# A change to a kernel

A Trainium2 kernel in raw Bass. Each change is traced through the code before it is run; then its result is given, and at the end why.

## The inputs

The reference program's inputs, by name, type and shape:

~~~text
L0_attn_x: float32 [8, 512, 256]
L0_attn_Wq: float32 [256, 256]
L0_attn_Wk: float32 [256, 256]
L0_attn_Wv: float32 [256, 256]
L0_ffn_gate_w: float32 [16, 256]
L0_ffn_w1: float32 [16, 256, 1024]
L0_ffn_w2: float32 [16, 1024, 256]
L1_attn_in_proj_w: float32 [1024, 256]
L1_attn_conv1d_w: float32 [512, 4]
L1_attn_conv1d_b: float32 [512]
L1_attn_x_proj_w: float32 [48, 512]
L1_attn_dt_proj_w: float32 [512, 16]
L1_attn_dt_proj_b: float32 [512]
L1_attn_A_log: float32 [512, 16]
L1_attn_D_param: float32 [512]
L1_attn_out_proj_w: float32 [256, 512]
L1_ffn_weight: float32 [256, 256]
L1_ffn_bias: float32 [256]
~~~

## The kernel

This version passes the check below. Parts that the changes do not touch are left out, as marked.

~~~python
from contextlib import ExitStack
import concourse.bass as bass
from concourse import mybir
F32 = mybir.dt.float32
BF16 = mybir.dt.bfloat16
I32 = mybir.dt.int32
U32 = mybir.dt.uint32
ALU = mybir.AluOpType
ACT = mybir.ActivationFunctionType
AX = mybir.AxisListType
P = 128
BATCH, SEQ, DM = 8, 512, 256
TT = SEQ // P
NT = BATCH * TT
KD = DM // P
# ... lines 16 to 26 left out
DC = DI // P
NS = 16
DTR = 16
TAPS = 4
NG = 4
# ... lines 32 to 39 left out
def scatter(nc, io, sb, t):
    nc.gpsimd.indirect_dma_start(io["dispatch"], bass.IndirectOffsetOnAxis(sb["slot"][:, t:t + 1].bitcast(U32), 0),
                                 sb["xn"][:, t, :], None, bounds_check=SLOTS - 1, oob_is_err=False).then_inc(sb["scattered"], 16)
def route_block(nc, io, sb):
    with ExitStack() as ctx:
# ... lines 45 to 86 left out
        xn_ready = sem("xn_ready1")
        xn_kept = sem("xn_kept1")
        xt_done = sem("xt_done1")
# ... lines 90 to 101 left out
        with nc.Block() as block:
# ... lines 103 to 122 left out
            def _(dve):
# ... lines 124 to 136 left out
                def normalise(b, par):
# ... lines 138 to 142 left out
                    n.then_inc(xn_ready, 1)
# ... lines 144 to 208 left out
            def _(pool):
                nc.gpsimd.memset(zeros[:, :], 0.0).then_inc(zeros_set, 1)
                nc.gpsimd.memset(sb["xn"][:, NT:, :], 0.0)
# ... lines 212 to 229 left out
            def _(act):
# ... lines 231 to 235 left out
                def pair(i):
                    for par in range(2):
                        for k in range(KD):
                            act.wait_ge(xt_done, i * (2 * KD) + (par * KD + k + 1))
                            nc.scalar.activation(xn_t[:, par, k, :], xt_ps[:, par, k, :], ACT.Copy).then_inc(xt_copied, 1)
                        nc.scalar.activation(sb["xn"][:, bass.ds(i * (2 * TT) + par * TT, TT), :], xn_cur[:, par, :, :],
# ... lines 242 to 256 left out
            def _(pe):
                pe.wait_ge(const_loaded, 64)
                def turn(b, par):
                    pe.wait_ge(xn_ready, b + 1)
                    for k in range(KD):
                        for t in range(TT):
                            m = nc.tensor.transpose(xt_ps[:, par, k, t * P:(t + 1) * P], xn_cur[:, par, t, k * P:(k + 1) * P],
                                                    sb["ident"][:, :])
                        m.then_inc(xt_done, 1)
# ... lines 266 to 280 left out
                turn(0, 0)
                with pe.Fori(0, BATCH // 2 - 1) as i:
                    for par in range(2):
                        turn(i * 2 + (par + 1), 1 - par)
                        project(par, i * (2 * KD) + (par + 1) * KD)
                count(0)
                turn(BATCH - 1, 1)
# ... lines 288 to 290 left out
def attend_block(nc, io, sb):
    with ExitStack() as ctx:
# ... lines 293 to 324 left out
        ps = ctx.enter_context(nc.psum_tensor("ps2", [P, 8, SEQ], F32))
# ... lines 326 to 328 left out
        xt_done = sem("xt_done2")
# ... lines 330 to 378 left out
        with nc.Block() as block:
# ... lines 380 to 443 left out
            def _(pool):
# ... lines 445 to 456 left out
                with pool.Fori(0, BATCH) as b:
                    for g in range(GROUPS):
# ... lines 459 to 469 left out
                        if g == 1:
                            pool.wait_ge(xt_done, (b + 1) * KD)
                            nc.gpsimd.tensor_copy(xn_cur[:, :, :], sb["xn"][:, bass.ds(b * TT + TT, TT), :]).then_inc(xn_copied, 1)
# ... lines 473 to 476 left out
            def _(act):
                def copy_turned(b):
                    for k in range(KD):
                        act.wait_ge(xt_done, b * KD + k + 1)
                        nc.scalar.activation(xn_t[:, k, :], ps[:, S0 + k, :], ACT.Copy).then_inc(xt_copied, 1)
                nc.scalar.activation(xn_cur[:, :, :], sb["xn"][:, 0:TT, :], ACT.Copy).then_inc(xn_copied, 1)
                copy_turned(0)
                with act.Fori(0, BATCH) as b:
# ... lines 485 to 504 left out
                    for n in range(ALL):
# ... lines 506 to 514 left out
                        if n in TURN_AT:
                            take_maxima(TURN_AT.index(n) + 1)
                    take_values(GROUPS - 1)
            @block.vector
            def _(dve):
# ... lines 520 to 543 left out
                with dve.Fori(0, BATCH) as b:
# ... lines 545 to 549 left out
                    def finish(g):
                        dve.wait_ge(o_turned, b * GROUPS + g + 1)
                        o = ps[:, TURN, :].rearrange("p (t h d) -> p t h d", t=TT, d=VW)
                        nc.vector.reciprocal(inv[:, :, :], o[:, :, :, HD])
                        dve.drain()
                        for t in range(TT):
                            r = nc.vector.tensor_tensor(
                                att[:, t, g * GH * HD:(g + 1) * GH * HD].rearrange("p (h d) -> p h d", d=HD),
                                o[:, t, :, 0:HD], inv[:, t, :].unsqueeze(2).broadcast_to([P, GH, HD]), ALU.mult)
                        r.then_inc(o_scaled, 1)
                        dve.drain()
                    take_expert(0)
                    for n in range(ALL):
# ... lines 563 to 572 left out
                        if n == 3 * STEPS + 2:
                            finish(0)
                    finish(1)
                    rope(b + 1, 0)
                    finish(2)
                    finish(3)
                    rope(b + 1, 1)
            @block.tensor
            def _(pe):
# ... lines 582 to 584 left out
                def turn_tokens(b):
                    pe.wait_ge(xn_copied, b + 1)
                    for k in range(KD):
# ... lines 588 to 590 left out
                        x.then_inc(xt_done, 1)
# ... lines 592 to 611 left out
                with pe.Fori(0, BATCH) as b:
# ... lines 613 to 706 left out
                    for n in range(ALL):
# ... lines 708 to 719 left out
                        if n + 1 in TURN_AT:
                            turn_maxima(TURN_AT.index(n + 1) + 1)
# ... lines 722 to 724 left out
                        elif n in PROJECT_AT:
                            project(b + 1, PROJECT_AT.index(n))
# ... lines 727 to 731 left out
def mix_block(nc, io, sb):
    with ExitStack() as ctx:
# ... lines 734 to 745 left out
        d_diag = buf("d_diag", [P, DC, P])
# ... lines 747 to 759 left out
        xn = buf("xn3", [P, TT, DM])
# ... lines 761 to 775 left out
        ps = ctx.enter_context(nc.psum_tensor("ps3", [P, 8, SEQ], F32))
# ... lines 777 to 790 left out
        rstd_ready = sem("rstd_ready3")
        xn_ready = sem("xn_ready3")
        res_ready = sem("res_ready")
        xt_done = sem("xt_done3")
# ... lines 795 to 803 left out
        dt_taken = sem("dt_taken")
        log_ready = sem("log_ready")
        delta_ready = sem("delta_ready")
        z_done = sem("z_done")
        z_taken = sem("z_taken")
        sz_ready = sem("sz_ready")
        bc_done = sem("bc_done")
        bc_ready = sem("bc_ready")
        decay_ready = sem("decay_ready")
        drive_ready = sem("drive_ready")
        state_ready = sem("state_ready")
        read_ready = sem("read_ready")
        summed = sem("summed")
        y_ready = sem("y_ready")
        quant_ready = sem("quant_ready")
        quant_turned = sem("quant_turned")
        quant_copied = sem("quant_copied")
        out_done = sem("out_done")
        out_ready = sem("out_ready")
        out_stored = sem("out_stored")
        CONSTS = 11
        PIECES = NS // NG * DC
        UNITS = PIECES
        HALVES = 2
        def run(eng, step):
            step(0, lambda K, k: k, True, False)
            with eng.Fori(0, (BATCH - 2) // 2) as i:
                step(1, lambda K, k: i * (2 * K) + (K + k), False, False)
                step(0, lambda K, k: i * (2 * K) + (2 * K + k), False, False)
            step(1, lambda K, k: (BATCH - 1) * K + k, False, True)
        def after(at):
            return lambda K, k: at(K, K + k)
        def before(at):
            return lambda K, k: at(K, k - K)
        FIRST = lambda K, k: k
        FINAL = lambda K, k: (BATCH - 1) * K + k
        def quantise(dve, k, tiles):
            cols = tiles * DM
            t = xn[:, 0:tiles, :]
            blk = t.rearrange("p t (n c) -> p (t n) c", c=QB)
            n = tiles * NBLK
            halves = t.rearrange("p (h t) c -> p h (t c)", h=2)
            scr = x_pad[:, 0:2, TAPS - 1:TAPS - 1 + cols // 2]
            amax, rec = absmax[:, 0:n], inv_scale[:, 0:n]
            wide = [P, n, QB]
            if k:
                dve.drain()
            if k == 0:
                nc.vector.tensor_reduce(amax, blk, AX.X, ALU.max, apply_absolute_value=True)
            elif k == 1:
                nc.vector.tensor_scalar(amax, amax, 1.0 / GRID_MAX, 1e-30, ALU.mult, ALU.max)
            elif k == 2:
                nc.vector.reciprocal(rec, amax)
            elif k == 3:
                nc.vector.tensor_tensor(blk, blk, rec.unsqueeze(2).broadcast_to(wide), ALU.mult)
            elif k == 4:
                nc.vector.tensor_scalar(scr.bitcast(I32), halves.bitcast(I32), 0x7F800000, None, ALU.bitwise_and)
            elif k == 5:
                nc.vector.tensor_scalar(scr, scr, 1.0, 4.0, ALU.max, ALU.min)
            elif k == 6:
                nc.vector.scalar_tensor_tensor(halves, scr, -2.0 ** -22, halves, ALU.mult, ALU.add)
            elif k == 7:
                nc.vector.scalar_tensor_tensor(halves, scr, 1.5 * 2.0 ** 20, halves, ALU.mult, ALU.add)
            elif k == 8:
                nc.vector.scalar_tensor_tensor(halves, scr, -1.5 * 2.0 ** 20, halves, ALU.mult, ALU.add)
# ... lines 869 to 874 stand in the diff
                for dst, src in ((in_w[:, :, :], io["in_proj_t"].rearrange("(k p) c -> p k c", p=P)),
                                 (conv_w[:, :, :], io["conv_w"]), (conv_b[:, :, :], io["conv_b"]),
                                 (x_w[:, :, :], io["x_proj_t"]), (dt_w[:, :], io["dt_proj_t"]), (dt_b[:, :, :], io["dt_b"]),
                                 (a_neg[:, :, :], io["a_log"]), (d_par[:, :, :], io["d_param"]), (out_w[:, :, :], io["out_proj_t"]),
                                 (xn[:, 0:2, :], io["fw"].rearrange("(t p) c -> p t c", p=P)),
                                 (bias[:, :], io["fbias"].broadcast_to([P, DM]))):
                    sp.dma_start(dst, src).then_inc(const_loaded, 16)
                sp.dma_start(x2[:, :, :], io["x1"][0]).then_inc(x1_loaded, 16)
                def load(b, src):
                    sp.wait_ge(xn_ready, b(1, 1))
                    sp.wait_ge(res_ready, b(1, 1))
                    sp.dma_start(x2[:, :, :], src).then_inc(x1_loaded, 16)
                def store(b, par, dst):
                    sp.wait_ge(out_ready, b(HALVES, HALVES))
                    sp.dma_start(dst.rearrange("(t p) c -> p t c", p=P), res[:, par, :, :]).then_inc(out_stored, 16)
                at = lambda b: lambda K, k: b * K + k
                load(FIRST, io["x1"][1])
                load(at(1), io["x1"][2])
                pairs = (BATCH - 3) // 2
                later = io["x1"][3:3 + 2 * pairs].rearrange("(i j) p t d -> i j p t d", j=2)
                outs = io["out"].rearrange("(i j) s d -> i j s d", j=2)
                with sp.Fori(0, pairs) as i:
                    for j in range(2):
                        store(lambda K, k: i * (2 * K) + (j * K + k), j, outs[i, j])
                        load(lambda K, k: i * (2 * K) + ((2 + j) * K + k), later[i, j])
                for b in range(2 * pairs, BATCH):
                    store(at(b), b % 2, io["out"][b])
                    if b + 3 < BATCH:
                        load(at(b + 2), io["x1"][b + 3])
                sp.wait_ge(out_stored, BATCH * 16)
            @block.gpsimd
            def _(pool):
                def gather(f, first):
                    if not first:
                        pool.wait_ge(x2_ready, f(1, 0))
                    nc.gpsimd.tensor_copy(slot_cur[:, :], sb["slot"][:, bass.ds(f(TT, 0), TT)])
                    nc.gpsimd.tensor_copy(gate_cur[:, :], sb["gate"][:, bass.ds(f(TT, 0), TT)]).then_inc(slot_ready, 1)
                    pool.drain()
                    for t in range(TT):
                        nc.gpsimd.indirect_dma_start(e_rows[:, t, :], None, io["expert_out"],
                                                     bass.IndirectOffsetOnAxis(slot_cur[:, t:t + 1].bitcast(U32), 0)).then_inc(e_gathered, 16)
                def root(f):
                    pool.wait_ge(var_ready, f(1, 1))
                    nc.gpsimd.tensor_tensor(rstd[:, :], rstd[:, :], neg_half[:, :], ALU.pow).then_inc(rstd_ready, 1)
                def add_bias(f, par, stored):
                    if stored:
                        pool.wait_ge(out_stored, f(16, -16))
                    pool.wait_ge(x2_ready, f(1, 1))
                    nc.gpsimd.tensor_tensor(res[:, par, :, :], x2[:, :, :], bias[:, :].unsqueeze(1).broadcast_to([P, TT, DM]),
                                            ALU.add).then_inc(res_ready, 1)
                def scale_input(f, par):
                    pool.wait_ge(delta_ready, f(1, 1))
                    nc.gpsimd.tensor_tensor(du[:, par, :, :], delta[:, par, :, :], u[:, :, :], ALU.mult)
                    pool.drain()
                def step(par, at, first, last):
                    f = after(at)
                    for n in range(PIECES):
                        g, c = n // DC, n % DC
                        if c == 0:
                            pool.wait_ge(bc_ready, at(UNITS, 4 * g + 2))
                        if n >= 4 or not first:
                            pool.wait_ge(summed, at(PIECES, n - 3))
                        nc.gpsimd.tensor_tensor(work[:, n % 4, :, :], bc[:, g % 2, 0, :, :],
                                                du[:, par, c, :].unsqueeze(1).broadcast_to([P, NG, SEQ]), ALU.mult).then_inc(drive_ready, 1)
                        if last:
# ... lines 940 to 946 stand in the diff
                        elif n == 15:
                            scale_input(f, 1 - par)
                gather(FIRST, True)
                nc.gpsimd.memset(neg_half[:, :], -0.5)
                pool.drain()
                nc.gpsimd.memset(x_pad[:, :, 0:TAPS - 1], 0.0)
                pool.drain()
                nc.gpsimd.memset(decay[:, :, :, 0:1], 0.0).then_inc(set_up, 1)
                pool.wait_ge(const_loaded, CONSTS * 16)
                root(FIRST)
                add_bias(FIRST, 0, False)
                scale_input(FIRST, 0)
                run(pool, step)
            @block.scalar
            def _(act):
                act.wait_ge(const_loaded, CONSTS * 16)
                nc.scalar.activation(a_neg[:, :, :], a_neg[:, :, :], ACT.Exp)
                act.drain()
                nc.scalar.activation(a_neg[:, :, :], a_neg[:, :, :], ACT.Copy, scale=-1.0).then_inc(a_ready, 1)
                for c in range(DC):
                    e = nc.scalar.activation(d_diag[:, c, :], sb["ident"][:, :], ACT.Copy, scale=d_par[:, c, :])
                e.then_inc(diag_ready, 1)
                for k in range(KD):
                    act.wait_ge(w_turned, k + 1)
                    nc.scalar.activation(fw_t[:, k, :], ps[:, TURN + k, 0:DM], ACT.Copy).then_inc(w_copied, 1)
                act.wait_ge(set_up, 1)
                act.drain()
                def copy_turned(f, par):
                    for k in range(KD):
                        act.wait_ge(xt_done, f(KD, k + 1))
                        nc.scalar.activation(xn_t[:, par, k, :], ps[:, TURN + k, :], ACT.Copy).then_inc(xt_copied, 1)
                def take_x(f, c):
                    act.wait_ge(in_done, f(DC, c + 1))
                    bank = ps[:, TURN + c % 2, :]
                    nc.scalar.activation(x_pad[:, c, TAPS - 1:], bank, ACT.Copy)
                    nc.scalar.activation(u[:, c, :], bank, ACT.Identity, scale=conv_w[:, c, TAPS - 1:TAPS],
                                         bias=conv_b[:, c, :]).then_inc(in_taken, 1)
                def silu_u(f):
                    act.wait_ge(conv_done, f(DC, DC))
                    nc.scalar.activation(u[:, :, :], u[:, :, :], ACT.Silu).then_inc(u_ready, 1)
                def copy_dt(f):
                    act.wait_ge(xp_done, f(1, 1))
                    nc.scalar.activation(dt_low[:, :], ps[2 * NS:2 * NS + DTR, TURN, :], ACT.Copy).then_inc(dt_copied, 1)
                def take_dt(f, par, c):
                    act.wait_ge(dt_done, f(DC, c + 1))
                    nc.scalar.activation(delta[:, par, c, :], ps[:, TURN + 1 - c % 2, :], ACT.Identity, bias=dt_b[:, c, :]).then_inc(dt_taken, 1)
                def log_part(par):
                    act.drain()
                    nc.scalar.activation(du[:, par, :, :], delta[:, par, :, :], ACT.Abs)
                    act.drain()
                    nc.scalar.activation(du[:, par, :, :], du[:, par, :, :], ACT.Exp, scale=-1.0)
                    act.drain()
                    nc.scalar.activation(du[:, par, :, :], du[:, par, :, :], ACT.Ln, bias=1.0).then_inc(log_ready, 1)
                def copy_unit(at, n, first):
                    g, i = n // 4, n % 4
                    act.wait_ge(bc_done, at(UNITS, n + 1))
                    if g >= 2 or not first:
                        act.wait_ge(read_ready if i >= 2 else drive_ready, at(PIECES, 4 * (g - 1)))
                    nc.scalar.activation(bc[:, g % 2, i // 2, 2 * (i % 2):2 * (i % 2) + 2, :], ps[:, SPREAD:SPREAD + 2, :],
                                         ACT.Copy).then_inc(bc_ready, 1)
                def copy_quant(at, par):
                    for k in range(KD):
                        act.wait_ge(quant_turned, at(KD, k + 1))
                        nc.scalar.activation(quant_t[:, par, k, :], ps[:, TURN + k, :], ACT.Copy).then_inc(quant_copied, 1)
# ... lines 1011 to 1016 stand in the diff
                        g, c = n // DC, n % DC
                        if n == 0:
                            act.wait_ge(delta_ready, at(1, 1))
                        if n >= 2 or not first:
                            act.wait_ge(state_ready, at(PIECES, n - 1))
                        for j in range(NG):
                            e = nc.scalar.activation(decay[:, n % 2, j, 1:], delta[:, par, c, 1:], ACT.Exp,
                                                     scale=a_neg[:, c, g * NG + j:g * NG + j + 1])
                        e.then_inc(decay_ready, 1)
                        if n + 3 < UNITS:
                            copy_unit(at, n + 3, first)
                        elif not last:
# ... lines 1029 to 1042 stand in the diff
                            continue
                        if n == 5:
                            copy_turned(f, 1 - par)
                        elif n in (6, 7):
                            if n == 6:
                                act.wait_ge(quant_turned, at(KD, KD))
                            take_x(f, 2 * n - 12)
                            take_x(f, 2 * n - 11)
                        elif n == 10:
                            silu_u(f)
                        elif n == 11:
                            copy_dt(f)
                        elif n == 12:
                            for k in range(DC):
                                take_dt(f, 1 - par, k)
                            log_part(1 - par)
                copy_turned(FIRST, 0)
                for c in range(DC):
                    take_x(FIRST, c)
                silu_u(FIRST)
                copy_dt(FIRST)
                for c in range(DC):
                    take_dt(FIRST, 0, c)
                log_part(0)
                for n in range(3):
                    copy_unit(FIRST, n, True)
                run(act, step)
            @block.vector
            def _(dve):
                def add_experts(f):
                    dve.wait_ge(slot_ready, f(1, 1))
                    dve.wait_ge(x1_loaded, f(16, 16))
                    dve.wait_ge(e_gathered, f(TT * 16, TT * 16))
                    for t in range(TT):
                        r = nc.vector.scalar_tensor_tensor(x2[:, t, :], e_rows[:, t, :], gate_cur[:, t:t + 1], x2[:, t, :],
                                                           ALU.mult, ALU.add)
                    r.then_inc(x2_ready, 1)
                    dve.drain()
                    for t in range(TT):
                        nc.vector.bn_stats(stats[:, t, :], x2[:, t, :])
                def variance():
                    dve.drain()
                    for t in range(TT):
                        nc.vector.bn_aggr(moments[:, t, :], stats[:, t, :])
                    dve.drain()
                    nc.vector.tensor_scalar(rstd[:, :], moments[:, :, 1], EPS, None, ALU.add).then_inc(var_ready, 1)
                def normalise(f):
                    dve.wait_ge(rstd_ready, f(1, 1))
                    for t in range(TT):
                        r = nc.vector.tensor_scalar(xn[:, t, :], x2[:, t, :], moments[:, t, 0:1], rstd[:, t:t + 1],
                                                    ALU.subtract, ALU.mult)
                    r.then_inc(xn_ready, 1)
                def convolve(f, c):
                    dve.wait_ge(in_taken, f(DC, c + 1))
                    for k in range(TAPS - 1):
                        if k:
                            dve.drain()
                        r = nc.vector.scalar_tensor_tensor(u[:, c, :], x_pad[:, c, k:k + SEQ], conv_w[:, c, k:k + 1],
                                                           u[:, c, :], ALU.mult, ALU.add)
                    r.then_inc(conv_done, 1)
                def split_bc(f, par):
                    dve.wait_ge(xp_done, f(1, 1))
                    dve.wait_ge(dt_copied, f(1, 1))
                    raw = ps[0:2 * NS, TURN, :]
                    nc.vector.tensor_copy(bc_parts[0:2 * NS, par, :], raw)
                    dve.drain()
                    nc.vector.tensor_tensor(bc_rest, raw, bc_parts[0:2 * NS, par, :], ALU.subtract)
                    dve.drain()
                    nc.vector.tensor_copy(bc_mid[:, :], bc_rest)
                    dve.drain()
                    nc.vector.tensor_copy(bc_parts[2 * NS:4 * NS, par, :], bc_mid[:, :])
                    nc.vector.tensor_tensor(bc_parts[4 * NS:6 * NS, par, :], bc_rest, bc_mid[:, :], ALU.subtract).then_inc(bc_split, 1)
                def softplus(f, par):
                    dve.wait_ge(log_ready, f(1, 1))
                    nc.vector.scalar_tensor_tensor(delta[:, par, :, :], delta[:, par, :, :], 0.0, du[:, par, :, :],
                                                   ALU.max, ALU.add).then_inc(delta_ready, 1)
                def read(at, n):
                    g = n // DC
                    dve.wait_ge(state_ready, at(PIECES, n + 1))
                    if n % DC == 0:
                        dve.wait_ge(bc_ready, at(UNITS, 4 * g + 4))
                    nc.vector.tensor_tensor(work[:, n % 4, :, :], work[:, n % 4, :, :], bc[:, g % 2, 1, :, :], ALU.mult).then_inc(read_ready, 1)
                def gate_y(at, c):
                    dve.wait_ge(summed, at(PIECES, PIECES - DC + c + 1))
                    dve.wait_ge(sz_ready, at(1, 1))
                    nc.vector.tensor_tensor(sz[:, c, :], ps[:, c, :], sz[:, c, :], ALU.mult).then_inc(y_ready, 1)
                def finish(at, par, h):
                    dve.wait_ge(out_done, at(HALVES, h + 1))
                    half = res[:, par, 2 * h:2 * h + 2, :]
                    nc.vector.tensor_tensor(half, half, ps[:, TURN + h, :].rearrange("p (t d) -> p t d", d=DM), ALU.add).then_inc(out_ready, 1)
                def step(par, at, first, last):
                    f, p = after(at), before(at)
                    for n in range(PIECES):
                        dve.wait_ge(decay_ready, at(PIECES, n + 1))
                        dve.wait_ge(drive_ready, at(PIECES, n + 1))
                        one = work[:, n % 4, :, :].rearrange("p j t -> p (j t)")
                        nc.vector.tensor_tensor_scan(one, decay[:, n % 2, :, :].rearrange("p j t -> p (j t)"), one, 0.0,
                                                     ALU.mult, ALU.add).then_inc(state_ready, 1)
                        if n:
                            read(at, n - 1)
# ... lines 1143 to 1181 stand in the diff
                q.then_inc(w_quant, 1)
                add_experts(FIRST)
                variance()
                dve.wait_ge(w_turned, KD)
                normalise(FIRST)
                for c in range(DC):
                    convolve(FIRST, c)
                split_bc(FIRST, 0)
                softplus(FIRST, 0)
                for k in range(QUANT_STEPS):
                    q = quantise(dve, k, TT)
# ... lines 1193 to 1199 stand in the diff
            @block.tensor
            def _(pe):
                def turn(src, done):
                    for k in range(KD):
                        for t in range(TT):
                            x = nc.tensor.transpose(ps[:, TURN + k, t * P:(t + 1) * P], src[:, t, k * P:(k + 1) * P], sb["ident"][:, :])
                        x.then_inc(done, 1)
                def in_proj(bank, col, par, done):
                    for k in range(KD):
                        x = nc.tensor.matmul(ps[:, bank, :], in_w[:, k, col:col + P], xn_t[:, par, k, :], start=(k == 0), stop=(k == KD - 1))
                    x.then_inc(done, 1)
                def project_x(f, par, c):
                    if c == 0:
                        pe.wait_ge(xt_copied, f(KD, KD))
                    if c >= 2:
                        pe.wait_ge(in_taken, f(DC, c - 1))
                    in_proj(TURN + c % 2, c * P, par, in_done)
                def project_z(at, par, c):
                    if c >= 2:
                        pe.wait_ge(z_taken, at(DC, c - 1))
                    in_proj(TURN + 1 - c % 2, DI + c * P, par, z_done)
                def project_bc(f):
                    pe.wait_ge(u_ready, f(1, 1))
                    for c in range(DC):
                        x = nc.tensor.matmul(ps[0:2 * NS + DTR, TURN, :], x_w[:, c, :], u[:, c, :], start=(c == 0), stop=(c == DC - 1))
                    x.then_inc(xp_done, 1)
                def project_dt(f):
                    pe.wait_ge(dt_copied, f(1, 1))
                    for c in range(DC):
                        if c == 1:
                            pe.wait_ge(bc_split, f(1, 1))
                        elif c >= 2:
                            pe.wait_ge(dt_taken, f(DC, c - 1))
                        nc.tensor.matmul(ps[:, TURN + 1 - c % 2, :], dt_w[:, c * P:(c + 1) * P], dt_low[:, :],
                                         start=True, stop=True).then_inc(dt_done, 1)
                def spread(at, par, n):
                    g, i = n // 4, n % 4
                    if n == 0:
                        pe.wait_ge(bc_split, at(1, 1))
                    if n or at is not FIRST:
                        pe.wait_ge(bc_ready, at(UNITS, n))
                    for j in range(2):
                        row = (i // 2) * NS + g * NG + 2 * (i % 2) + j
                        x = nc.tensor.matmul(ps[:, SPREAD + j, :], pick[:, row, :], bc_parts[:, par, :], start=True, stop=True)
                    x.then_inc(bc_done, 1)
                def sum_states(at, n):
                    pe.wait_ge(read_ready, at(PIECES, n + 1))
                    for j in range(NG):
                        x = nc.tensor.matmul(ps[:, n % DC, :], sb["ident"][:, :], work[:, n % 4, j, :],
                                             start=False, stop=(n >= PIECES - DC and j == NG - 1))
                    x.then_inc(summed, 1)
                def out_proj(par, t):
                    o = ps[:, TURN + t // 2, (t % 2) * DM:(t % 2) * DM + DM]
                    for c in range(DC):
                        nc.tensor.matmul(o, sz[:, c, t * P:(t + 1) * P], out_w[:, c, :], start=(c == 0), stop=False)
                    for k in range(KD):
# ... lines 1256 to 1261 stand in the diff
                        if n + 4 < UNITS:
# ... lines 1263 to 1295 stand in the diff
                            else:
                                pe.wait_ge(out_ready, p(HALVES, HALVES))
# ... lines 1298 to 1315 stand in the diff
                        x = nc.tensor.transpose(ps[:, TURN + k, t * P:(t + 1) * P], xn[:, t, k * P:(k + 1) * P], sb["ident"][:, :])
                    x.then_inc(w_turned, 1)
                pe.wait_ge(w_copied, KD)
                pe.wait_ge(set_up, 1)
                pe.wait_ge(xn_ready, 1)
                turn(xn, xt_done)
                for c in range(DC):
                    project_x(FIRST, 0, c)
                pe.wait_ge(in_taken, DC)
                project_bc(FIRST)
                project_dt(FIRST)
                for n in range(4):
                    spread(FIRST, 0, n)
                pe.wait_ge(diag_ready, 1)
                run(pe, step)
                sum_states(FINAL, PIECES - 1)
                pe.wait_ge(z_taken, BATCH * DC)
                pe.wait_ge(y_ready, BATCH * DC)
                for t in range(TT):
                    out_proj(1, t)
_INS = ["x", "attn_w", "cos", "sin", "gate_t", "w1", "w2", "in_proj_t", "conv_w", "conv_b", "x_proj_t", "dt_proj_t",
        "dt_b", "a_log", "d_param", "out_proj_t", "fw", "fbias", "ident", "tri", "rev"]
def layer_kernel(nc, io):
    io["dispatch"] = nc.dram_tensor("dispatch", (SLOTS, DM), F32, kind="Internal").ap()
    io["expert_out"] = nc.dram_tensor("expert_out", (SLOTS + P, DM), F32, kind="Internal").ap()
    io["parts"] = nc.dram_tensor("qk_parts", (3, 4, HD, P // HD, SEQ), BF16, kind="Internal").ap()
    io["maxima"] = nc.dram_tensor("maxima", (MROWS * GH, SEQ), BF16, kind="Internal").ap()
    io["x1"] = nc.dram_tensor("x1", (BATCH, P, TT, DM), F32, kind="Internal").ap()
    with ExitStack() as ctx:
        sb = {
            "ident": ctx.enter_context(nc.sbuf_tensor("ident_sb", [P, P], F32)),
            "slot": ctx.enter_context(nc.sbuf_tensor("slot_sb", [P, NT], I32)),
            "gate": ctx.enter_context(nc.sbuf_tensor("gate_sb", [P, NT], F32)),
        }
        sb["scattered"] = ctx.enter_context(nc.semaphore("scattered"))
        sb["pick"] = ctx.enter_context(nc.sbuf_tensor("pick_sb", [3 * 2 * NS, 2 * NS, P], BF16))
        with nc.sbuf_tensor("xn_sb", [P, NT + TT, DM], F32) as xn:
            sb["xn"] = xn
            route_block(nc, io, sb)
            attend_block(nc, io, sb)
        mix_block(nc, io, sb)
def layout(inputs):
    import numpy as np
    i = {k: np.asarray(v) for k, v in inputs.items()}
    wq, wk, wv = i["L0_attn_Wq"], i["L0_attn_Wk"], i["L0_attn_Wv"]
    pos = np.arange(SEQ, dtype=np.float32)
    inv = np.power(np.float32(10000.0), np.float32(-2.0) * np.arange(HD // 2, dtype=np.float32) / np.float32(HD)).astype(np.float32)
    ang = pos[:, None] * inv[None, :]
    cos = np.tile(np.repeat(np.cos(ang), 2, axis=-1).T, (P // HD, 1))
    sin = np.tile(np.repeat(np.sin(ang), 2, axis=-1).T, (P // HD, 1))
    sin = sin * np.where(np.arange(P) % 2 == 0, -1.0, 1.0)[:, None]
    chan = lambda a: np.ascontiguousarray(a.reshape(DC, P, -1).transpose(1, 0, 2))
    order = np.concatenate([np.arange(DTR, DTR + 2 * NS), np.arange(DTR)])
    return {
        "x": i["L0_attn_x"],
        "attn_w": np.concatenate([wq.T, wk.T, wv.T], axis=1),
        "cos": cos.astype(np.float32), "sin": sin.astype(np.float32),
        "gate_t": i["L0_ffn_gate_w"].T, "w1": i["L0_ffn_w1"], "w2": i["L0_ffn_w2"],
        "in_proj_t": i["L1_attn_in_proj_w"].T, "conv_w": chan(i["L1_attn_conv1d_w"]), "conv_b": chan(i["L1_attn_conv1d_b"]),
        "x_proj_t": chan(i["L1_attn_x_proj_w"][order].T), "dt_proj_t": i["L1_attn_dt_proj_w"].T,
        "dt_b": chan(i["L1_attn_dt_proj_b"]), "a_log": chan(i["L1_attn_A_log"]), "d_param": chan(i["L1_attn_D_param"]),
        "out_proj_t": chan(i["L1_attn_out_proj_w"].T), "fw": i["L1_ffn_weight"], "fbias": i["L1_ffn_bias"].reshape(1, DM),
        "ident": np.eye(P, dtype=np.float32), "tri": np.triu(np.ones((P, P), np.float32)),
        "rev": np.tile(EXPERTS - np.arange(EXPERTS, dtype=np.float32), (P, 1)),
    }
# ... lines 1381 to 1392 left out
~~~

## The check

Each version is built for the chip and then run in the instruction-level simulator with its race detector on. The run must end, and the outputs must be finite and agree with the reference within bounds. A version can fail by a data race, a semaphore race, a deadlock, NaN or inf, wrong values, a read of memory that it has not written, or a refusal by the build. The simulator fills memory that was never written with NaN and refuses most reads of bytes that still belong to an earlier tile.

## Change 1, to the kernel above

~~~diff
--- before.py
+++ after.py
@@ -869,6 +869,7 @@
             else:
                 return nc.vector.tensor_tensor(blk, blk, amax.unsqueeze(2).broadcast_to(wide), ALU.mult)
         QUANT_STEPS = 10
+        QUANT_AT = {4: (0,), 9: (1, 2, 3), 11: (4, 5, 6), 12: (7,), 14: (8,), 15: (9,)}
         with nc.Block() as block:
             @block.sync
             def _(sp):
@@ -940,7 +941,7 @@
                             continue
                         if n == 0:
                             gather(f, False)
-                        elif n == 5:
+                        elif n == 4:
                             root(f)
                         elif n == 12:
                             add_bias(f, 1 - par, not first)
@@ -1011,6 +1012,7 @@
                 def take_z(at, c):
                     act.wait_ge(z_done, at(DC, c + 1))
                     nc.scalar.activation(sz[:, c, :], ps[:, TURN + 1 - c % 2, :], ACT.Copy).then_inc(z_taken, 1)
+                Z_AT = {13: (0,), 14: (1,), 15: (2, 3)}
                 def step(par, at, first, last):
                     f = after(at)
                     for n in range(PIECES):
@@ -1029,14 +1031,12 @@
                             copy_unit(f, n + 3 - UNITS, False)
                         if n == 3:
                             copy_quant(at, par)
-                        if n == 13:
-                            if not first:
-                                act.wait_ge(out_done, at(HALVES, 0))
-                            for k in range(2):
+                        if n == 13 and not first:
+                            act.wait_ge(out_done, at(HALVES, 0))
+                        if n in Z_AT:
+                            for k in Z_AT[n]:
                                 take_z(at, k)
-                        elif n == 14:
-                            for k in range(2, DC):
-                                take_z(at, k)
+                        if n == 15:
                             act.drain()
                             nc.scalar.activation(sz[:, :, :], sz[:, :, :], ACT.Silu).then_inc(sz_ready, 1)
                         if last:
@@ -1143,39 +1143,31 @@
                         elif not first:
                             read(p, PIECES - 1)
                         if not first:
-                            if n in (0, 1, 2):
-                                gate_y(p, n + 1)
-                            elif n in (9, 10):
-                                finish(p, 1 - par, n - 9)
-                        if n == PIECES - 1:
-                            gate_y(at, 0)
+                            if n < DC:
+                                gate_y(p, n)
+                            elif n in (8, 10):
+                                finish(p, 1 - par, (n - 8) // 2)
                         if last:
                             continue
-                        if n == 2:
+                        if n == 1:
                             add_experts(f)
+                        elif n == 2:
+                            variance()
                         elif n == 3:
-                            variance()
-                        elif n == 4:
                             dve.wait_ge(quant_turned, at(KD, KD))
                             normalise(f)
                         elif n in (5, 6, 7, 8):
                             convolve(f, n - 5)
                         elif n == 10:
-                            quantise(dve, 0, TT)
                             split_bc(f, 1 - par)
-                        elif n == 11:
-                            for k in (1, 2, 3):
-                                quantise(dve, k, TT)
-                        elif n == 12:
-                            for k in (4, 5, 6):
-                                quantise(dve, k, TT)
                         elif n == 13:
                             softplus(f, 1 - par)
-                        elif n == 14:
-                            for k in (7, 8):
-                                quantise(dve, k, TT)
-                        elif n == 15:
-                            quantise(dve, 9, TT).then_inc(quant_ready, 1)
+                        for k in QUANT_AT.get(n, ()):
+                            if k == 0:
+                                dve.drain()
+                            q = quantise(dve, k, TT)
+                            if k == QUANT_STEPS - 1:
+                                q.then_inc(quant_ready, 1)
                 dve.wait_ge(const_loaded, CONSTS * 16)
                 for k in range(QUANT_STEPS):
                     q = quantise(dve, k, KD)
@@ -1193,7 +1185,7 @@
                 q.then_inc(quant_ready, 1)
                 run(dve, step)
                 read(FINAL, PIECES - 1)
-                for c in range(1, DC):
+                for c in range(DC):
                     gate_y(FINAL, c)
                 for h in range(HALVES):
                     finish(FINAL, 1, h)
@@ -1256,6 +1248,8 @@
                         x = nc.tensor.matmul(o, quant_t[:, par, k, t * P:(t + 1) * P], fw_t[:, k, :], start=False, stop=(k == KD - 1))
                     if t % 2:
                         x.then_inc(out_done, 1)
+                OUT_AT = [6, 7, 8, 9]
+                Z_AT = {12: (0,), 13: (1,), 14: (2, 3)}
                 def step(par, at, first, last):
                     f, p = after(at), before(at)
                     for n in range(PIECES):
@@ -1263,33 +1257,25 @@
                             spread(at, par, n + 4)
                         elif not last:
                             spread(f, 1 - par, n + 4 - UNITS)
-                        if n < DC:
+                        if 1 <= n <= DC:
                             if not first:
-                                pe.wait_ge(y_ready, p(DC, n + 1))
-                            nc.tensor.matmul(ps[:, n, :], d_diag[:, n, :], u[:, n, :], start=True, stop=False)
-                        if n == 2:
+                                pe.wait_ge(y_ready, p(DC, n))
+                            nc.tensor.matmul(ps[:, n - 1, :], d_diag[:, n - 1, :], u[:, n - 1, :], start=True, stop=False)
+                        if n == 1:
                             if first:
                                 pe.wait_ge(dt_taken, at(DC, DC))
                             else:
                                 pe.wait_ge(z_taken, p(DC, DC))
                             pe.wait_ge(quant_ready, at(1, 1))
                             turn(xn, quant_turned)
-                        elif n == 4 and not last:
-                            pe.wait_ge(xn_ready, f(1, 1))
-                            pe.wait_ge(quant_copied, at(KD, KD))
-                            turn(xn, xt_done)
-                        elif n in (5, 6) and not last:
-                            for c in range(2):
-                                project_x(f, 1 - par, 2 * (n - 5) + c)
-                        elif n in (7, 8, 9) and not first:
-                            if n == 7:
+                        elif n in OUT_AT and not first:
+                            if n == OUT_AT[0]:
                                 pe.wait_ge(y_ready, p(DC, DC))
                                 if last:
                                     pe.wait_ge(quant_copied, at(KD, KD))
                                 else:
                                     pe.wait_ge(in_taken, f(DC, DC))
-                            for t in ((0,), (1,), (2, 3))[n - 7]:
-                                out_proj(1 - par, t)
+                            out_proj(1 - par, OUT_AT.index(n))
                         elif n == 10 and not last:
                             if first:
                                 pe.wait_ge(in_taken, f(DC, DC))
@@ -1298,18 +1284,25 @@
                             project_bc(f)
                         elif n == 11 and not last:
                             project_dt(f)
-                        elif n in (12, 13):
+                        elif n in Z_AT:
                             if n == 12:
                                 if last:
                                     pe.wait_ge(out_ready, p(HALVES, HALVES))
                                 else:
                                     pe.wait_ge(dt_taken, f(DC, DC))
-                            for c in range(2):
-                                project_z(at, par, 2 * (n - 12) + c)
+                            for c in Z_AT[n]:
+                                project_z(at, par, c)
                         if n:
                             sum_states(at, n - 1)
                         elif not first:
                             sum_states(p, PIECES - 1)
+                        if n == 3 and not last:
+                            pe.wait_ge(xn_ready, f(1, 1))
+                            pe.wait_ge(quant_copied, at(KD, KD))
+                            turn(xn, xt_done)
+                        elif n in (4, 5) and not last:
+                            for c in range(2):
+                                project_x(f, 1 - par, 2 * (n - 4) + c)
                 pe.wait_ge(w_quant, 1)
                 for k in range(KD):
                     for t in range(KD):
~~~

### Trace

**Step 1. The hunks in order.**
- New table `QUANT_AT`: the ten `quantise` parts go to pieces 4, 9, 11, 12, 14, 15 (`xn`, `absmax`, `inv_scale`, `x_pad`).
- Pool: `root(f)` moves from piece 5 to 4 (`rstd`, `var_ready`, `rstd_ready`).
- Scalar: `take_z` is spread over 13, 14, 15, and Silu moves to 15 (`sz`, `z_taken`, `sz_ready`).
- Vector: `gate_y(p, n)` runs at 0..3, `finish` at 8 and 10, `add_experts` at 1, `variance` at 2, `normalise` at 3; quantise part 0 gains a drain.
- Vector tail: `gate_y(FINAL, c)` runs for all four c.
- Tensor: `d_diag` matmuls move to pieces 1..4, the quant turn to 1, `out_proj` to 6..9, `project_z` to 12..14; the xn turn goes to the end of 3 and `project_x` to the end of 4 and 5.

Constants: DC = 4, KD = 2, PIECES = UNITS = 16, HALVES = 2.

**Step 2. Sum banks 0..3.** Could a start matmul wipe a live sum? On these banks tensor piece 0 runs only `sum_states(p, 15)`, on bank 3. Piece 1 starts bank 0 after `pe.wait_ge(y_ready, p(DC, n))` with n = 1, then adds state 0 into bank 0. Piece 4 starts bank 3 after y_ready 4, then adds state 3. Each start precedes the first add of its own bank. `gate_y(p, c)` reads bank c after `summed` p(16, 13 + c), and its increment is what the start waits for. In the first step no wait on `y_ready` is needed, as nothing in `mix_block` used these banks before. The later steps behave alike. Read and write of one bank never overlap.

**Step 3. Counts of y_ready.** Steps 1..7 give four each (28) and the tail gives four: 32 = BATCH * DC. This meets the final wait. In the passing code c = 0 came at piece 15; the tail now starts at 0, so none is lost or doubled.

**Step 4. `u` under the later `d_diag`.** Piece 4 reads `u[:, 3, :]`, while `take_x(f, c)` overwrites `u`. The latter waits `in_done` f(4, 1), raised by `project_x` at the end of piece 4, behind that matmul. The Trainium skill's tensor engine page states that matmuls start and complete in program order. The increment covers the read.

**Step 5. The early chain at pieces 1 to 4: is there a cycle?** Vector piece 1 waits for `slot_ready`, given by pool piece 0, and for `x1_loaded`. For step s, SP loads x1[s+1] after store(s−2), whose `out_ready` came at piece 10 of step s−1, and after `res_ready` s+1 from pool piece 12 of step s−1. All are earlier. In the first step the load needs only `xn_ready` 1 and `res_ready` 1, both from prologues.
Vector piece 3 waits `rstd_ready`, from pool piece 4. Pool piece 4 needs bc_ready 6 (scalar piece 2, fed by spread unit 5 at tensor piece 1), summed 1 (tensor piece 1) and var_ready (vector piece 2). Tensor piece 1 needs y_ready p 1 (vector piece 0), z_taken and quant_ready of the previous step, and read_ready 1 (vector piece 1). Nothing there needs vector piece 3's end, so the chain is acyclic.

**Step 6. `xn` and the TURN banks, pieces 1 to 5.** `normalise` overwrites `xn` after `quant_turned` at(2, 2), so the turn has read it. The second turn waits `xn_ready` and `quant_copied`, so scalar has emptied both banks. It sits after `sum_states(at, 2)`, whose read_ready 3 comes earlier in vector piece 3. `project_x(0)` at the end of piece 4 waits for `xt_copied`, given at scalar piece 5. That piece needs bc_done 9, from `spread` unit 8 at the start of tensor piece 4, and scan 3. Both come first.

**Step 7. Pieces 5 to 7.** `project_x(2)` at the end of tensor piece 5 waits in_taken 1, given at scalar piece 6. Scalar piece 6 needs scan 4 and bc_done 10 (start of tensor piece 5). Vector piece 5's `convolve` waits on the same event, after its scan and read. Tensor piece 6 waits in_taken 4 before its own sum; scalar piece 7 gives it, needing scan 5, read_ready 4 and bc_done 11 from the spread at the start of tensor piece 6. This closes.

**Step 8. Output projection.** t = 0, 1 write halves of TURN at 6 and 7; t = 2, 3 write TURN+1 at 8 and 9. Does the second start harm the first half? It clears bits, not data, and group t = 0 is complete; the Trainium skill's PSUM page says so. `finish` h = 0 at vector piece 8 reads TURN after out_done 1, while the tensor engine is on TURN+1. Half 1 is read at piece 10 after out_done 2. `project_bc` waits out_ready p(2, 2), issued before `split_bc` in vector piece 10. In the last step, piece 6 waits `quant_copied`, and the z projection at 12 waits out_ready.

**Step 9. `sz` and z.** `project_z(0)` at 12 goes to TURN+1 after dt_taken, and (1) at 13 to TURN. At 14, (2) waits z_taken 1 (scalar 13) and (3) waits z_taken 2 (scalar 14). Scalar 14 needs scan 12 and spread unit f 1 from tensor 13: no cycle. Scalar 15 takes 2 and 3, drains, then Silu raises `sz_ready`, which `gate_y` awaits. The one `out_done` at(2, 0) wait at 13 precedes every overwrite of `sz`. The next step's turn at piece 1 waits z_taken p(4, 4), so the banks are emptied. In the last step Silu stands before `if last:`, so it still runs.

**Step 10. Quantise in its new places.** Part 0 at 4 reads `xn` written at 3: the Trainium skill's vector page warns that same-engine reads can be stale, and the added `dve.drain()` answers this. Part 3 at 9 overwrites `xn`: has tensor finished turning it? `convolve` at 8 waited in_taken 4, which follows in_done, xt_copied and both xt_done counts. Yes. Part 4 at 11 uses `x_pad` channels 0 and 1 as scratch; their convolutions ran at 5 and 6 and parts k > 0 drain. Part 8 ends at 14. Scalar's next `take_x` waits quant_turned, which follows quant_ready from part 9. `absmax` has no other printed user between parts 0 and 9. `q` is used only for k = 9, which returns an instruction.

**Step 11. Remaining shared state.** `stats` to `moments` keeps its drain in `variance`. `rstd` is rewritten at vector 2 and rooted at pool 4, with semaphores both ways. `gather` rewrites `gate_cur` after x2_ready f(1, 0). `finish` one piece earlier touches `res[1-par]`, whose bias add was at pool 12 of an earlier step, ahead of the drive_ready that vector awaited. Pool piece 12 waits out_stored for batch s−1, whose store follows vector piece 10; vector needs no later pool piece to reach 10. No operand shape, dtype or allocation changes.

**Step 12. Weighing.** No fault was found. The riskiest new access is quantise part 3 rewriting `xn` two pieces earlier; `dve.wait_ge(in_taken, f(DC, c + 1))` at c = 3 closes it. Next is the delayed `d_diag` read of `u`, closed by in-order matmuls ahead of `in_done`. The forecast is that the version passes.

Verdict before the run: it passes the check (chance of passing: 88 in 100).

### Result

The version passed the check.

## Why change 1 passed

A near version failed with a data race:

~~~text
RaceCondition: Single-core race (core 0)
READ(xn3) without proper synchronization with prior op WRITE(xn3) which is DVE instruction #1153, but this READ is only synchronized with DVE instructions through #1151.
Prior Instruction I-4308 : DVE TensorScalarPtr wait:S[rstd_ready3]>=2 out=[dt.float32@xn3_set:[[1024, 128], [1, 256]]] in=[dt.float32@x2_set:[[1024, 128], [1, 256]], dt.float32@moments3_set:[[8, 128], [1, 1]], dt.float32@rstd3_set:[[4, 128], [1, 1]]] op0=AluOpType.subtract reverse0=False op1=AluOpType.mult reverse1=False apply_transpose=False is_tensor_scalar_addr=False is_scalar_tensor_tensor=False is_tensor_tensor_scan=False negate_second_output=False 
[cut]
~~~

From that version to this one:

~~~diff
--- before.py
+++ after.py
@@ -1164,4 +1164,6 @@
                             softplus(f, 1 - par)
                         for k in QUANT_AT.get(n, ()):
+                            if k == 0:
+                                dve.drain()
                             q = quantise(dve, k, TT)
                             if k == QUANT_STEPS - 1:
~~~

The sharpest place is `xn` between `normalise` and part 0 of `quantise`. The change puts `normalise(f)` at vector piece 3 and, through `QUANT_AT = {4: (0,), ...}`, the `tensor_reduce` of part 0 at piece 4. Inside `quantise` the drain is guarded by `if k:`, so part 0 has none of its own. Piece 4's scan and `read` come between, but neither waits on the completion of `normalise`. The new `if k == 0: dve.drain()` closes the gap.

The near version lacks just those two lines. Its message names a READ of `xn3` against the `TensorScalarPtr` write, DVE #1153, carrying `rstd_ready3>=2`, which is `normalise` in the first step. The reader, likely part 0's `tensor_reduce`, was synchronised only through #1151.

In the earlier passing kernel `normalise` ran at piece 4 and part 0 at piece 10. The `dve.drain()` calls inside `convolve`, at pieces 5 to 8, stood between them.

The rule comes from the message: queue order on the vector engine does not order a read after a write. The Trainium skill's vector page agrees that a same-engine read-after-write is not made safe by issue order. It also reports that one intervening vector op removed the measured staleness. Two ops intervene here, so the harm on a chip without the drain is not run.

The trace in hindsight. The forecast was right. Step 10 decided it: it pairs part 0 at piece 4 with `xn` written at piece 3 and names the added `dve.drain()`, the line the near version lacks. Step 12 ranked part 3's rewrite of `xn` as the riskiest access, while the near run failed at the read of `xn`, likely part 0's. Step 10 rests partly on left-out code: it says `absmax` has no other printed user. The pass settles, for the simulator, the doubts in steps 5 to 9 about wait cycles and reuse of the TURN banks; it says nothing about the chip.

To carry over. When a vector read is moved closer to the vector write it depends on, check which drains or waits stood between them before and whether one still does. A helper that drains only for `k > 0` leaves its first part to the caller.
